# A change to a kernel

A Trainium2 kernel in raw Bass. Each change is traced through the code before it is run; then its result is given, and at the end why.

## The inputs

The reference program's inputs, by name, type and shape:

~~~text
L0_attn_hidden_states: float32 [4, 1024, 256]
L0_attn_ln_weight: float32 [256]
L0_attn_in_proj_w: float32 [1216, 256]
L0_attn_conv_w: float32 [640, 4]
L0_attn_conv_b: float32 [640]
L0_attn_dt_bias: float32 [64]
L0_attn_A_log: float32 [64]
L0_attn_D: float32 [64]
L0_attn_norm_weight: float32 [512]
L0_attn_out_proj_w: float32 [256, 512]
L0_ffn_gate_w: float32 [64, 256]
L0_ffn_experts_w1: float32 [64, 176, 256]
L0_ffn_experts_w2: float32 [64, 256, 176]
L0_ffn_shared_gate_up: float32 [704, 256]
L0_ffn_shared_down: float32 [256, 352]
~~~

## The kernel

This version passes the check below. Parts that the changes do not touch are left out, as marked.

~~~python
import numpy as np
import concourse.bass as bass
from concourse import mybir
from contextlib import ExitStack, contextmanager
F32 = mybir.dt.float32
ALU = mybir.AluOpType
ACT = mybir.ActivationFunctionType
B, T, H = 4, 1024, 256
CI, NS, NH, P = 512, 64, 64, 8
TAPS, CH = 4, 32
EPS = 1e-5
TILE = 128
NT = B * T // TILE
HALF = TILE // 2
PAIRS = B // 2
KH = H // 128
XB = CI // 128
NB = XB + 1
CT = TILE // CH
HQ = 4
HG = NH // HQ
GT = 4
NG = NT // GT
NE, EI, TOPK = 64, 176, 6
EK = EI // 2
SI = 2 * EI
SB = -(-SI // 128)
REGION = B * T + 128
BLANK = REGION // 32
# ... lines 30 to 32 left out
assert MAXT >= B * T * TOPK // 128 + NE
LEAD = 4
def done(n, back=0):
    return n + 1 + LEAD - back
def wait_alone(eng, sem, value, passed):
    eng.wait_ge(sem, value)
    eng.sem_inc(passed, 1)
@contextmanager
def loop_semaphores(nc, names):
    with ExitStack() as ctx:
        sems = {name: ctx.enter_context(nc.semaphore(name)) for name in names.split()}
        with nc.Block() as block:
            @block.vector
            def _(dve):
                for s in sems.values():
                    dve.sem_inc(s, LEAD)
        yield sems
        with nc.Block() as block:
            @block.vector
# ... lines 52 to 309 stand in the diff
             "s0 s1 decayed0 state0 decayed1 state1 "
             "y_scaled y_both y_gated y_sq out_done ms_eps rms xl attn x_loaded0 x_loaded1 pool_passed")
    with loop_semaphores(nc, names) as s, ExitStack() as ctx:
        def sb(name, shape):
# ... lines 314 to 326 stand in the diff
        v = sb("v", [128, 2, CT, HG, CH])
        m = v
# ... lines 329 to 340 stand in the diff
        pa, pb, pc, pd, pg, ph = (bank(f"bank_{k}") for k in ("xbc", "bc", "out", "x", "diag", "off"))
        ring = [bank("ring0"), bank("ring1")]
        parts = (range(0, 2), range(2, NB))
# ... lines 344 to 381 stand in the diff
                return [res["tokT"][:, bass.ds(n, 1), k, :].rearrange("p a b -> p (a b)") for k in range(KH)]
            def project_xbc(n, part):
                xt = tokens(n)
                pe.wait_ge(s[("gate", "cb_masked")[part]], done(n, 1))
                for b in parts[part]:
                    for k in range(KH):
                        last = nc.tensor.matmul(projected[b], c["w_xbc"][:, k, b * 128:(b + 1) * 128], xt[k],
                                                start=(k == 0), stop=(k == KH - 1))
                last.then_inc(s[("proj_x0", "proj_xbc")[part]], 1)
            def project_gate(n):
                xt = tokens(n)
                pe.wait_ge(s["tap0"], done(n))
                for b in range(XB):
                    for k in range(KH):
                        last = nc.tensor.matmul(pa[:, b * 128:(b + 1) * 128], c["w_gate"][:, k, b * 128:(b + 1) * 128],
                                                xt[k], start=(k == 0), stop=(k == KH - 1))
                last.then_inc(s["proj_gate"], 1)
            def turn(n, q):
                xbc = cv[:, q].rearrange("p a b c -> p a (b c)")
                pe.wait_ge(s["xbc"], done(n))
                nc.tensor.transpose(pb[:, 0:128], xbc[:, XB, :], c["ident"][:]).then_inc(s["turned_bc"], 1)
                pe.wait_ge(s["e_exp"], done(n, 1))
                for b in range(XB):
                    last = nc.tensor.transpose(pd[:, b * 128:(b + 1) * 128], xbc[:, b, :], c["ident"][:])
                last.then_inc(s["turned_x"], 1)
# ... lines 407 to 413 left out
            def decay_sums(n, q, chunks):
                pe.wait_ge(s["masked_dA"], done(n))
                for ch in chunks:
                    if ch >= 2:
                        pe.wait_ge(s[f"m{ch - 2}"], done(n))
                    else:
                        pe.wait_ge(s[f"state{ch}"], done(n, 1))
                    nc.tensor.matmul(ring[ch % 2][:], c["later"][:], v[:, q, ch].rearrange("p a b -> p (a b)"),
                                     start=True, stop=True).then_inc(s[f"d{ch}"], 1)
# ... lines 423 to 429 left out
            def within_chunks(n, q, chunks):
# ... lines 431 to 437 left out
                for ch in chunks:
                    pe.wait_ge(s[f"m{ch}"], done(n))
# ... lines 440 to 446 left out
            def states(n, q, j):
# ... lines 448 to 456 left out
                for b in range(2):
                    ch, rows = 2 * b + j, slice(CH * (2 * b + j), CH * (2 * b + j) + CH)
# ... lines 459 to 461 left out
            def project_out(n, q):
                pe.wait_ge(s["y_gated"], done(n))
                pe.wait_ge(s["attn"], done(n, 1))
                for b in range(XB):
                    last = nc.tensor.matmul(pc[:, 0:H], y[:, q, b * 128:(b + 1) * 128], c["w_out"][:, b, :],
                                            start=(b == 0), stop=(b == XB - 1))
                pe.wait_ge(s["y_sq"], done(n))
                for b in range(XB):
                    last = nc.tensor.matmul(pc[:, H:H + 1], ysq[:, q, b * 128:(b + 1) * 128], c["ones"][:, 0:1],
                                            start=(b == 0), stop=(b == XB - 1))
# ... lines 472 to 506 left out
        def _(act):
            def newest_tap(n, q):
                act.wait_ge(s["taps_halo"], done(n, 2))
                act.wait_ge(s["xbc"], done(n, 1))
                for blocks, ready, sem in zip(parts, ("proj_x0", "proj_xbc"), ("tap0", "tap1")):
                    act.wait_ge(s[ready], done(n))
                    for b in blocks:
                        src = projected[b].rearrange("p (a t) -> p a t", a=2)
                        nc.scalar.activation(xw[:, q, b, :, TAPS - 1:], src, ACT.Copy)
                        last = nc.scalar.activation(acc[:, b], src, ACT.Identity,
                                                    bias=c["conv_b"][:, b:b + 1], scale=c["conv_w"][:, b, TAPS - 1:TAPS])
# ... lines 518 to 534 left out
            def spread(n, q):
                act.wait_ge(s["x_dt"], done(n))
                act.wait_ge(s["y_diag"], done(n, 2))
                for ch in range(CT):
                    for h in range(HQ):
                        src = xdt[CH * ch:CH * ch + CH, q, :].rearrange("p (g h c) -> p g h c", h=HQ, c=P)[:, :, h, :]
# ... lines 541 to 546 left out
            def layer_input(n, q, it):
                act.wait_ge(s[f"x_loaded{q}"], 16 * it + 16 + LEAD)
                act.wait_ge(s["attn"], done(n, 2))
                nc.scalar.activation(xl[:, q], xin[:, q], ACT.Identity, bias=res["nbias"][:, bass.ds(n, 1)],
                                     scale=res["rstd"][:, bass.ds(n, 1)]).then_inc(s["xl"], 1)
# ... lines 552 to 582 left out
        def _(pool):
            def stage(n, q):
                wait_alone(pool, s["e_sum"], done(n, 2), s["pool_passed"])
                dA = res["dA"][:, bass.ds(n, 1), :].rearrange("p a b -> p (a b)")
# ... lines 587 to 589 left out
                for ch in range(CT):
                    dA = res["dAp"][:, ch, bass.ds(n, 1), :].rearrange("p a b -> p (a b)")
# ... lines 592 to 594 left out
            def rms(n, q):
                pool.wait_ge(s["ms_eps"], done(n))
                nc.gpsimd.tensor_tensor(small[:, q, 1:2], small[:, q, 0:1], c["minus_half"][:, 0:1], ALU.pow)\
                    .then_inc(s["rms"], 1)
# ... lines 599 to 693 left out
            def mean_square(n, q):
                dve.wait_ge(s["out_done"], done(n))
                nc.vector.tensor_scalar(small[:, q, 0:1], pc[:, H:H + 1], 1.0 / CI, EPS, ALU.mult, ALU.add)\
                    .then_inc(s["ms_eps"], 1)
# ... lines 698 to 700 left out
                nc.vector.scalar_tensor_tensor(res["attn"][:, bass.ds(n, 1), :].rearrange("p a b -> p (a b)"),
                                               pc[:, 0:H], small[:, q, 1:2], xl[:, q], ALU.mult, ALU.add)\
# ... lines 703 to 742 left out
def route(nc, once, c, tok, x_tiles, xm_rows, places):
# ... lines 744 to 747 left out
    with loop_semaphores(nc, names) as s, ExitStack() as ctx:
        def sb(name, shape, dt=F32):
            return ctx.enter_context(nc.sbuf_tensor(name, shape, dt))
        xin = sb("p3_x", [128, 2, GT, H])
# ... lines 752 to 754 left out
        st = sb("p3_st", [128, 2, 2, GT, 6])
        mv = sb("p3_mv", [128, 2, 2, GT, 2])
        small = sb("p3_small", [128, 2, 12, GT])
# ... lines 758 to 770 left out
        banks = [ctx.enter_context(nc.psum_tensor(f"p3_bank{k}", [128, 512], F32)) for k in range(8)]
        turn, rt, gbank, ubank, cnt = banks[0:2], banks[2], banks[3:5], banks[5:7], banks[7]
        blocks = [(b, min(128, SI - 128 * b)) for b in range(SB)]
        cleared = once("route_cleared")
        with nc.Block() as block:
            @block.vector
            def _(dve):
                nc.vector.memset(runs[:], 0.0).then_inc(cleared, 1)
                dve.wait_ge(cleared, 1)
        block = ctx.enter_context(nc.Block())
# ... lines 781 to 810 left out
            def nbias(n, q, w, a_rstd, a_nbias):
                dve.wait_ge(s[a_rstd], done(n))
                nc.vector.scalar_tensor_tensor(small[:, q, 3 * w + 2], mv[:, q, w, :, 0], -1.0, small[:, q, 3 * w + 1],
                                               ALU.mult, ALU.mult).then_inc(s[a_nbias], 1)
# ... lines 815 to 933 left out
            def rstd(n, q, w, var, rstd):
                pool.wait_ge(s[var], done(n))
                nc.gpsimd.tensor_tensor(small[:, q, 3 * w + 1], small[:, q, 3 * w], c["minus_half"][:, 0:GT], ALU.pow)\
                    .then_inc(s[rstd], 1)
# ... lines 938 to 1053 left out
                nc.tensor.matmul(cnt[:, 0:GT * NE], c["before"][:], sel[:, q].rearrange("p a b -> p (a b)"),
                                 start=True, stop=False)
# ... lines 1056 to 1081 left out
        def sb(name, shape, dt=F32):
            return ctx.enter_context(nc.sbuf_tensor(name, shape, dt))
# ... lines 1084 to 1095 left out
        ps = ctx.enter_context(nc.psum_tensor("p4_ps", [128, NE], F32))
# ... lines 1097 to 1100 left out
        block = ctx.enter_context(nc.Block())
        @block.tensor
        def _(pe):
            nc.tensor.matmul(ps[:], c["all"][:], tok["run"][:], start=True, stop=True).then_inc(counted, 1)
            for j in range(J):
                pe.wait_ge(listed_loaded[j], 16)
                nc.tensor.transpose(ps_rows[:, 128 * j:128 * j + 128], listed[:, j], c["ident"][:]).then_inc(rows_turned, 1)
# ... lines 1108 to 1157 left out
            then(nc.vector.tensor_copy(tok["rows"][:, 0:MAXT].rearrange("p (t j) -> p j t", j=J),
                                       ps_rows[:].rearrange("p (j t) -> p j t", j=J)))
        @block.gpsimd
        def _(pool):
            scatter_group(nc, tok, 1, range(GT))
            pool.wait_ge(tok["scattered"][1], 16 * GT * TOPK * (NG // 2))
            for j in range(J):
                pool.wait_ge(pages_ready, j + 1)
                pool.indirect_dma_start(listed[:, j], None, places.rearrange("(a b) o -> a (b o)", b=128),
                                        bass.IndirectOffsetOnAxis(ap=page[:, j:j + 1], axis=0)).then_inc(listed_loaded[j], 16)
        @block.scalar
        def _(act):
            act.wait_ge(experts_ready, J)
            act.dma_start(tab_dram.rearrange("(p j) -> p j", p=128), expert[:]).then_inc(experts_stored, 16)
            act.wait_ge(experts_stored, 16)
            act.dma_start(tok["tile"][:, 0:MAXT], tab_dram[None, :]).then_inc(experts_loaded, 16)
            act.wait_ge(experts_loaded, 16)
def experts(nc, once, c, tok, dram, xm_rows, y_rows):
    WIDE = 4
    x_loaded = [once(f"expert_x_loaded{q}") for q in range(WIDE)]
# ... lines 1178 to 1180 left out
    with loop_semaphores(nc, names) as s, ExitStack() as ctx:
        def sb(name, shape, dt=F32):
            return ctx.enter_context(nc.sbuf_tensor(name, shape, dt))
# ... lines 1184 to 1195 left out
        block = ctx.enter_context(nc.Block())
# ... lines 1197 to 1236 left out
            def turn(n, q, it):
                pe.wait_ge(x_loaded[q], 16 * it + 16)
                for k in range(KH):
                    last = nc.tensor.transpose(ps_x[q % 2][:, k * TILE:(k + 1) * TILE], xe[:, q, k * 128:(k + 1) * 128],
                                               c["ident"][:])
                last.then_inc(s["turned"], 1)
# ... lines 1243 to 1281 left out
        def _(dve):
            def rows(n, q):
                nc.vector.tensor_copy(idx[:, q], tok["rows"][:, bass.ds(n, 1)]).then_inc(s["rows"], 1)
            def keep_xT(n, q):
                dve.wait_ge(s["turned"], done(n))
                dve.wait_ge(s["h"], done(n, 2))
                nc.vector.tensor_copy(xT[:, q % 2], ps_x[q % 2][:, 0:KH * TILE]).then_inc(s["xT"], 1)
# ... lines 1289 to 1310 left out
        def _(act):
# ... lines 1312 to 1335 left out
def combine(nc, once, c, tok, y_rows, out):
# ... lines 1337 to 1341 left out
    with loop_semaphores(nc, names) as s, ExitStack() as ctx:
        def sb(name, shape, dt=F32):
            return ctx.enter_context(nc.sbuf_tensor(name, shape, dt))
# ... lines 1345 to 1351 left out
        res = sb("p6_res", [128, WIDE, H])
        st = sb("p6_st", [128, WIDE, 6])
        mv = sb("p6_mv", [128, WIDE, 2])
        small = sb("p6_small", [128, WIDE, 4])
        block = ctx.enter_context(nc.Block())
# ... lines 1357 to 1359 left out
        def _(pool):
# ... lines 1361 to 1366 left out
            def rstd(n, q):
                pool.wait_ge(s["var"], done(n))
                nc.gpsimd.tensor_tensor(small[:, q, 1:2], small[:, q, 0:1], c["minus_half"][:, 0:1], ALU.pow)\
                    .then_inc(s["rstd"], 1)
# ... lines 1371 to 1384 left out
        def _(dve):
            def slots(n, q):
# ... lines 1387 to 1390 left out
                for k in range(TOPK):
                    last = nc.vector.scalar_tensor_tensor(junk[:, q, k], c["expert"][:], choice[:, q, k:k + 1],
                                                          tok["shift"][:], ALU.is_equal, ALU.mult,
                                                          accum_out=shift[:, q, k:k + 1])
                last.then_inc(s["shifts"], 1)
                dve.wait_ge(s["shifts"], done(n))
                nc.vector.tensor_tensor(slot[:, q], tile_of(tok["slot"], n), shift[:, q], ALU.add).then_inc(s["slots"], 1)
            def sums(n, q, it):
                dve.wait_ge(gathered[q], 16 * TOPK * it + 16 * TOPK)
                dve.wait_ge(s["result"], done(n, WIDE))
                for k in range(TOPK):
# ... lines 1402 to 1404 left out
                    nc.vector.scalar_tensor_tensor(acc[:, q], yg[:, q, k, :], wt[:, q, k:k + 1], before,
                                                   ALU.mult, ALU.add).then_inc(s[f"sum{k}"], 1)
                dve.wait_ge(s[f"sum{TOPK - 1}"], done(n))
                nc.vector.bn_stats(st[:, q], acc[:, q]).then_inc(s["stats"], 1)
                wait_alone(dve, s["stats"], done(n), s["dve_passed"])
                nc.vector.bn_aggr(mv[:, q], st[:, q]).then_inc(s["mean_var"], 1)
                dve.wait_ge(s["mean_var"], done(n))
                nc.vector.tensor_scalar(small[:, q, 0:1], mv[:, q, 1:2], EPS, None, ALU.add).then_inc(s["var"], 1)
            def nbias(n, q):
                dve.wait_ge(s["rstd"], done(n))
                nc.vector.scalar_tensor_tensor(small[:, q, 2:3], mv[:, q, 0:1], -1.0, small[:, q, 1:2],
                                               ALU.mult, ALU.mult).then_inc(s["nbias"], 1)
            def result(n, q, it):
                dve.wait_ge(s["norm"], done(n))
                dve.wait_ge(s[f"stored{q}"], 16 * it + LEAD)
                nc.vector.tensor_tensor(res[:, q], acc[:, q], tile_of(tok["x2"], n), ALU.add).then_inc(s["result"], 1)
# ... lines 1421 to 1443 left out
        def _(act):
            with act.Fori(0, NT // WIDE) as it:
                for q in range(WIDE):
                    n = WIDE * it + q
                    act.wait_ge(s["nbias"], done(n))
                    nc.scalar.activation(acc[:, q], acc[:, q], ACT.Identity, bias=small[:, q, 2:3], scale=small[:, q, 1:2])\
                        .then_inc(s["norm"], 1)
        @block.sync
        def _(sp):
            with sp.Fori(0, NT // WIDE) as it:
                for q in range(WIDE):
                    n = WIDE * it + q
                    sp.wait_ge(s["result"], done(n))
                    sp.dma_start(tile_of(out, n), res[:, q]).then_inc(s[f"stored{q}"], 16)
            for q in range(WIDE):
                sp.wait_ge(s[f"stored{q}"], 16 * (NT // WIDE) + LEAD)
def build(nc, src, dram, out):
    xm_rows = nc.dram_tensor("xm_rows", (B * T + 128, H), F32, kind="Internal").ap()
    places = nc.dram_tensor("places", (NE * REGION, 1), F32, kind="Internal").ap()
    y_rows = nc.dram_tensor("y_rows", (MAXT * 128 + 128, H), F32, kind="Internal").ap()
    tab_dram = nc.dram_tensor("tile_table", (MAXT,), mybir.dt.int32, kind="Internal").ap()
    with ExitStack() as ctx:
        def sb(name, shape, dt=F32):
# ... lines 1467 to 1485 stand in the diff
               "zero": zero,
               "left": sb("left", [1, 1], mybir.dt.int32),
               "xm": attn, "x2": sb("x2", [128, NT, H]), "shared": sb("shared", [128, NT, H]),
               "weight": sb("weight", [128, NT, TOPK]), "slot": sb("slot", [128, NT, TOPK]),
               "choice": sb("choice", [128, NT, TOPK]), "shift": sb("shift", [128, NE]), "rows": sb("rows", [128, MAXT + 8]),
               "run": sb("run", [128, NE]), "tile": sb("tile", [1, MAXT + 4], mybir.dt.int32),
               "freed": sb("freed", [1, NE], mybir.dt.int32), "rounds": sb("rounds", [1, 1], mybir.dt.int32)}
        route(nc, once, c, tok, dram["x"], xm_rows, places)
        tables(nc, once, c, tok, places, tab_dram)
        experts(nc, once, c, tok, dram, xm_rows, y_rows)
        combine(nc, once, c, tok, y_rows, out)
def constants():
    p, l = np.arange(128)[:, None], np.arange(128)[None, :]
    same = (p // CH) == (l // CH)
    f = np.float32
    k = {"ident": np.eye(128), "ones": np.ones((128, 4)), "minus_half": np.full((128, 8), -0.5)}
    k["later"] = same & (p > l)
    k["until"] = same & (p <= l)
# ... lines 1504 to 1514 left out
def kernel(L0_attn_hidden_states, L0_attn_ln_weight, L0_attn_in_proj_w, L0_attn_conv_w, L0_attn_conv_b, L0_attn_dt_bias,
# ... lines 1516 to 1521 left out
    def rows(a):
# ... lines 1523 to 1554 left out
    src = {n: nc.dram_tensor("in_" + n, a.shape, F32, kind="ExternalInput").ap() for n, a in arrays.items()}
    dram = {n: nc.dram_tensor("in_" + n, a.shape, F32, kind="ExternalInput").ap() for n, a in big.items()}
# ... lines 1557 to 1561 left out
~~~

## The check

Each version is built for the chip and then run in the instruction-level simulator with its race detector on. The run must end, and the outputs must be finite and agree with the reference within bounds. A version can fail by a data race, a semaphore race, a deadlock, NaN or inf, wrong values, a read of memory that it has not written, or a refusal by the build. The simulator fills memory that was never written with NaN and refuses most reads of bytes that still belong to an earlier tile. The race detector takes semaphore waits and drains, with what follows from them, as order. Queue order serves between TensorE's matmuls and transposes, except in the row-tile case below; on another engine it does not order a compute instruction's write after an earlier compute instruction's read, whatever the distance. It also counts as data races, when nothing orders them, two engines on one PSUM bank and 32-partition quadrant, reads included; two matmuls from different row tiles of one tiling mode into one bank and quadrant; and two Pool instructions in which different Q7 cores both read or both write the same 16 partitions, the cores being counted from each operand's start partition. A wait on an engine's compute instruction covers its earlier compute instructions. Most reads of SBUF or PSUM bytes last written under another tensor's name are refused, padding included.

## Change 1, to the kernel above

~~~diff
--- before.py
+++ after.py
@@ -52,258 +52,277 @@
             def _(dve):
                 for s in sems.values():
                     dve.sem_clear(s)
-def load_constants(nc, sb, once, src):
-    early = ("minus_half", "ident", "ln_w", "w_dt", "dt_bias", "a_log", "later", "whole0", "whole1")
-    c = {name: sb("c_" + name, list(ap.shape), F32) for name, ap in src.items()}
-    loaded, a_exp, late_loaded = once("constants_loaded"), once("a_exp"), once("late_constants_loaded")
-    with nc.Block() as block:
+def prepare(nc, once, c, src, res, kept, x_tiles, places, xm_rows):
+    early = ("ident", "minus_half", "ln_w", "w_dt", "dt_bias", "a_log", "later", "whole0", "whole1")
+    late = ("w_xbc", "w_gate", "conv_b", "conv_w", "until32", "until32q", "until", "ones", "w_out", "norm_w", "skip")
+    later = [name for name in src if name not in early + late]
+    X = 3
+    QT = 8
+    NQ = NT // QT
+    W = QT * NH
+    names = ("early_loaded late_loaded later_loaded cleared blanked w_dt_scaled a_exp weights_scaled "
+             "stats mean_var var scale eps_var rstd nbias kept_stats normed turned kept_xT dt_done dt_kept "
+             "absolute small_exp one_more log correction correction2 softplus dA sums0 sums1 sums2 exps0 exps1 exps2 states_dt halved "
+             "permuted permuted_kept")
+    with ExitStack() as ctx:
+        def sb(name, shape):
+            return ctx.enter_context(nc.sbuf_tensor(name, shape, F32))
+        s = {name: once("p1_" + name) for name in names.split()}
+        x_loaded = [once(f"p1_x_loaded{q}") for q in range(X)]
+        xin = sb("p1_x", [128, X, GT, H])
+        xl = sb("p1_xl", [128, 2, GT, H])
+        st = sb("p1_st", [128, 2, GT, 6])
+        mv = sb("p1_mv", [128, 2, GT, 2])
+        small = sb("p1_small", [128, 2, 4, GT])
+        e = sb("p2_e", [128, NQ, W])
+        u = sb("p2_u", [128, NQ, W])
+        lg = sb("p2_l", [128, NQ, W])
+        ps_turn = [ctx.enter_context(nc.psum_tensor(f"p1_turn{q}", [128, GT * TILE], F32)) for q in range(3)]
+        ps_dt = [ctx.enter_context(nc.psum_tensor(f"p1_dt{q}", [128, GT, NH], F32)) for q in range(2)]
+        ps = [ctx.enter_context(nc.psum_tensor(f"p2_sum{k}", [128, W], F32)) for k in range(2)]
+        ps_perm = ctx.enter_context(nc.psum_tensor("p2_perm", [128, CT, QT * HG], F32))
+        block = ctx.enter_context(nc.Block())
+        def piece(name, n):
+            return res[name][:, n * QT:(n + 1) * QT, :].rearrange("p a b -> p (a b)")
+        def group(a, g):
+            return a[:, g * GT:(g + 1) * GT]
         @block.sync
         def _(sp):
-            for name in early:
-                sp.dma_start(c[name][:], src[name]).then_inc(loaded, 16)
-            sp.wait_ge(loaded, 16 * len(early))
-        @block.scalar
-        def _(act):
-            act.wait_ge(loaded, 16 * len(early))
-            nc.scalar.activation(c["a_log"][:], c["a_log"][:], ACT.Exp).then_inc(a_exp, 1)
-            act.wait_ge(a_exp, 1)
-    return c, {name: ap for name, ap in src.items() if name not in early}, late_loaded
-def norm_in(nc, c, res, x_tiles, late, late_loaded):
-    names = ("x_loaded0 x_loaded1 stats mean_var var_eps rstd nbias ln sum_sq ms_eps rms xn turned "
-             "scaled kept dt_done dt_kept kept_stats dve_passed pool_passed")
-    with loop_semaphores(nc, names) as s, ExitStack() as ctx:
-        def sb(name, shape):
-            return ctx.enter_context(nc.sbuf_tensor(name, shape, F32))
-        xin = sb("p1_x", [128, 2, GT, H])
-        xl = sb("p1_xl", [128, 2, GT, H])
-        sq = sb("p1_sq", [128, 2, GT, H])
-        st = sb("p1_st", [128, 2, GT, 6])
-        mv = sb("p1_mv", [128, 2, GT, 2])
-        small = sb("p1_small", [128, 2, 6, GT])
-        xs = sb("p1_xs", [128, 2, KH, GT * TILE])
-        ps_turn = [[ctx.enter_context(nc.psum_tensor(f"p1_turn{q}{k}", [128, GT * TILE], F32)) for k in range(KH)]
-                   for q in range(2)]
-        ps_dt = [ctx.enter_context(nc.psum_tensor(f"p1_dt{q}", [128, GT, NH], F32)) for q in range(2)]
-        block = ctx.enter_context(nc.Block())
-        @block.sync
-        def _(sp):
-            with sp.Fori(0, NG // 2) as it:
-                for q in range(2):
-                    n = 2 * it + q
-                    sp.wait_ge(s["ln"], done(n, 2))
-                    sp.dma_start(xin[:, q], x_tiles[:, bass.ds(n * GT, GT), :]).then_inc(s[f"x_loaded{q}"], 16)
-            for name, ap in late.items():
-                sp.dma_start(c[name][:], ap).then_inc(late_loaded, 16)
+            def load(g):
+                if g >= X:
+                    sp.wait_ge(s["normed"], g - X + 1)
+                sp.dma_start(xin[:, g % X], group(x_tiles, g)).then_inc(x_loaded[g % X], 16)
+            for g in range(X):
+                load(g)
+            for name in late:
+                sp.dma_start(c[name][:], src[name]).then_inc(s["late_loaded"], 16)
+            for g in range(X, NG):
+                load(g)
+            for name in later:
+                sp.dma_start(c[name][:], src[name]).then_inc(s["later_loaded"], 16)
+            parts_of_places = places.rearrange("(a p r) o -> a p (r o)", p=128, r=BLANK)
+            sp.wait_ge(s["cleared"], 1)
+            for part in parts_of_places:
+                sp.dma_start(part, kept["blank"][:]).then_inc(s["blanked"], 16)
+            sp.dma_start(xm_rows[B * T:B * T + 128, :], kept["zero"][:]).then_inc(s["blanked"], 16)
+            sp.wait_ge(s["late_loaded"], 16 * len(late))
+            sp.wait_ge(s["later_loaded"], 16 * len(later))
+            sp.wait_ge(s["blanked"], 16 * (NE * REGION // (128 * BLANK) + 1))
         @block.vector
         def _(dve):
-            def variance(n, q, it):
-                dve.wait_ge(s[f"x_loaded{q}"], 16 * it + 16 + LEAD)
+            def moments(g):
+                q = g % 2
+                dve.wait_ge(x_loaded[g % X], 16 * (g // X + 1))
+                if g >= 2:
+                    dve.wait_ge(s["normed"], g - 1)
                 for t in range(GT):
-                    last = nc.vector.bn_stats(st[:, q, t, :], xin[:, q, t, :])
+                    last = nc.vector.bn_stats(st[:, q, t, :], xin[:, g % X, t, :])
                 last.then_inc(s["stats"], 1)
-                wait_alone(dve, s["stats"], done(n), s["dve_passed"])
+                dve.wait_ge(s["stats"], g + 1)
                 for t in range(GT):
                     last = nc.vector.bn_aggr(mv[:, q, t, :], st[:, q, t, :])
                 last.then_inc(s["mean_var"], 1)
-                dve.wait_ge(s["mean_var"], done(n))
-                nc.vector.tensor_scalar(small[:, q, 0], mv[:, q, :, 1], EPS, None, ALU.add).then_inc(s["var_eps"], 1)
-            def nbias(n, q):
-                dve.wait_ge(s["rstd"], done(n))
+                dve.wait_ge(s["mean_var"], g + 1)
+                nc.vector.tensor_scalar(small[:, q, 0], mv[:, q, :, 1], 1.0 + EPS, EPS * EPS, ALU.mult, ALU.add)\
+                    .then_inc(s["var"], 1)
+                nc.vector.tensor_scalar(small[:, q, 1], mv[:, q, :, 1], EPS, None, ALU.add).then_inc(s["eps_var"], 1)
+            def biases(g):
+                q = g % 2
+                dve.wait_ge(s["scale"], g + 1)
                 nc.vector.scalar_tensor_tensor(small[:, q, 3], mv[:, q, :, 0], -1.0, small[:, q, 2],
                                                ALU.mult, ALU.mult).then_inc(s["nbias"], 1)
-                dve.wait_ge(s["nbias"], done(n))
-                nc.vector.tensor_copy(res["rstd"][:, bass.ds(n * GT, GT)], small[:, q, 2])
-                nc.vector.tensor_copy(res["nbias"][:, bass.ds(n * GT, GT)], small[:, q, 3]).then_inc(s["kept_stats"], 1)
-            def mean_square(n, q):
-                dve.wait_ge(s["sum_sq"], done(n))
-                nc.vector.tensor_scalar(small[:, q, 1], small[:, q, 4], 1.0 / H, EPS, ALU.mult, ALU.add)\
-                    .then_inc(s["ms_eps"], 1)
-            def scale(n, q):
-                dve.wait_ge(s["rms"], done(n))
-                for t in range(GT):
-                    last = nc.vector.tensor_scalar(xl[:, q, t, :], xl[:, q, t, :], small[:, q, 5, t:t + 1],
-                                                   None, ALU.mult)
-                last.then_inc(s["xn"], 1)
-            def add_bias(n, q):
-                dve.wait_ge(s["dt_done"], done(n))
-                nc.vector.tensor_tensor(res["dt"][:, bass.ds(n * GT, GT), :], ps_dt[q][:, :, :],
+                dve.wait_ge(s["rstd"], g + 1)
+                nc.vector.scalar_tensor_tensor(group(res["nbias"], g), mv[:, q, :, 0], -1.0, group(res["rstd"], g),
+                                               ALU.mult, ALU.mult).then_inc(s["kept_stats"], 1)
+            def add_bias(g):
+                dve.wait_ge(s["dt_done"], g + 1)
+                nc.vector.tensor_tensor(group(res["dt"], g), ps_dt[g % 2][:],
                                         c["dt_bias"][:, None, :].to_broadcast([128, GT, NH]),
                                         ALU.add).then_inc(s["dt_kept"], 1)
-            def group_round(n, q, it, ahead=True, behind=True):
-                mean_square(n, q)
-                if ahead:
-                    variance(n + 1, 1 - q, it)
-                scale(n, q)
-                if ahead:
-                    nbias(n + 1, 1 - q)
-                if behind:
-                    add_bias(n - 1, 1 - q)
-            variance(0, 0, 0)
-            nbias(0, 0)
-            group_round(0, 0, 0, behind=False)
-            with dve.Fori(0, NG // 2 - 1) as it:
-                group_round(2 * it + 1, 1, it + 1)
-                group_round(2 * it + 2, 0, it + 1)
-            group_round(NG - 1, 1, None, ahead=False)
-            add_bias(NG - 1, 1)
-        @block.gpsimd
-        def _(pool):
-            def rstd(n, q):
-                pool.wait_ge(s["var_eps"], done(n))
-                nc.gpsimd.tensor_tensor(small[:, q, 2], small[:, q, 0], c["minus_half"][:, 0:GT], ALU.pow)\
-                    .then_inc(s["rstd"], 1)
-            def rms(n, q):
-                pool.wait_ge(s["ms_eps"], done(n))
-                nc.gpsimd.tensor_tensor(small[:, q, 5], small[:, q, 1], c["minus_half"][:, 0:GT], ALU.pow)\
-                    .then_inc(s["rms"], 1)
-            def keep(n, q):
-                wait_alone(pool, s["scaled"], done(n), s["pool_passed"])
-                for k in range(KH):
-                    last = nc.gpsimd.tensor_copy(res["tokT"][:, bass.ds(n * GT, GT), k, :],
-                                                 xs[:, q, k, :].rearrange("p (a b) -> p a b", a=GT))
-                last.then_inc(s["kept"], 1)
-            rstd(0, 0)
-            rms(0, 0)
-            rstd(1, 1)
-            with pool.Fori(0, NG // 2 - 1) as it:
-                for q in (1, 0):
-                    n = 2 * it + 2 - q
-                    rms(n, q)
-                    rstd(n + 1, 1 - q)
-                    keep(n - 1, 1 - q)
-            rms(NG - 1, 1)
-            keep(NG - 2, 0)
-            keep(NG - 1, 1)
-        @block.scalar
-        def _(act):
-            def norm(n, q):
-                act.wait_ge(s["nbias"], done(n))
-                act.wait_ge(s["turned"], done(n, 2))
-                for t in range(GT):
-                    last = nc.scalar.activation(xl[:, q, t, :], xin[:, q, t, :], ACT.Identity,
-                                                bias=small[:, q, 3, t:t + 1], scale=small[:, q, 2, t:t + 1])
-                last.then_inc(s["ln"], 1)
-                act.wait_ge(s["ln"], done(n))
-                for t in range(GT):
-                    last = nc.scalar.activation(sq[:, q, t, :], xl[:, q, t, :], ACT.Square,
-                                                accum_out=small[:, q, 4, t:t + 1])
-                last.then_inc(s["sum_sq"], 1)
-            def scale_turned(n, q):
-                act.wait_ge(s["turned"], done(n))
-                act.wait_ge(s["kept"], done(n, 2))
-                act.wait_ge(s["dt_done"], done(n, 2))
-                for k in range(KH):
-                    last = nc.scalar.activation(xs[:, q, k, :], ps_turn[q][k][:, :], ACT.Identity,
-                                                scale=c["ln_w"][:, k:k + 1])
-                last.then_inc(s["scaled"], 1)
-            norm(0, 0)
-            norm(1, 1)
-            scale_turned(0, 0)
-            with act.Fori(0, NG // 2 - 1) as it:
-                for q in (1, 0):
-                    n = 2 * it + 2 - q
-                    norm(n + 1, 1 - q)
-                    scale_turned(n, q)
-            scale_turned(NG - 1, 1)
-        @block.tensor
-        def _(pe):
-            with pe.Fori(0, NG // 2) as it:
-                for q in range(2):
-                    n = 2 * it + q
-                    pe.wait_ge(s["xn"], done(n))
-                    pe.wait_ge(s["scaled"], done(n, 2))
-                    for k in range(KH):
-                        for t in range(GT):
-                            last = nc.tensor.transpose(ps_turn[q][k][:, t * TILE:(t + 1) * TILE],
-                                                       xl[:, q, t, k * 128:(k + 1) * 128], c["ident"][:])
-                    last.then_inc(s["turned"], 1)
-                    pe.wait_ge(s["scaled"], done(n))
-                    pe.wait_ge(s["dt_kept"], done(n, 2))
-                    for t in range(GT):
-                        for k in range(KH):
-                            last = nc.tensor.matmul(ps_dt[q][:, t, :], xs[:, q, k, t * TILE:(t + 1) * TILE],
-                                                    c["w_dt"][:, k, :], start=(k == 0), stop=(k == KH - 1))
-                    last.then_inc(s["dt_done"], 1)
-def decays(nc, c, res):
-    QT = 8
-    NQ = NT // QT
-    W = QT * NH
-    names = "absolute small_exp one_more log correction correction2 halved softplus dA sums exps states_dt permuted permuted_kept"
-    with loop_semaphores(nc, names) as s, ExitStack() as ctx:
-        def sb(name, shape):
-            return ctx.enter_context(nc.sbuf_tensor(name, shape, F32))
-        e = sb("p2_e", [128, NQ, W])
-        u = sb("p2_u", [128, NQ, W])
-        lg = sb("p2_l", [128, NQ, W])
-        ps = [ctx.enter_context(nc.psum_tensor(f"p2_sum{k}", [128, W], F32)) for k in range(3)]
-        ps_perm = [ctx.enter_context(nc.psum_tensor(f"p2_perm{k}", [128, W], F32)) for k in range(CT)]
-        block = ctx.enter_context(nc.Block())
-        def piece(name, n):
-            return res[name][:, n * QT:(n + 1) * QT, :].rearrange("p a b -> p (a b)")
-        @block.scalar
-        def _(act):
-            for n in range(NQ):
-                nc.scalar.activation(e[:, n], piece("dt", n), ACT.Abs).then_inc(s["absolute"], 1)
-            for n in range(NQ):
-                act.wait_ge(s["absolute"], done(n))
-                nc.scalar.activation(e[:, n], e[:, n], ACT.Exp, scale=-1.0).then_inc(s["small_exp"], 1)
-            for n in range(NQ):
-                act.wait_ge(s["one_more"], done(n))
-                nc.scalar.activation(lg[:, n], u[:, n], ACT.Ln).then_inc(s["log"], 1)
-            for n in range(NQ):
-                act.wait_ge(s["sums"], done(n))
-                for k, name in enumerate(("to_end", "decay0", "decay1")):
-                    last = nc.scalar.activation(piece(name, n), ps[k][:], ACT.Exp)
-                last.then_inc(s["exps"], 1)
-                act.wait_ge(s["permuted"], done(n))
-                for ch in range(CT):
-                    last = nc.scalar.activation(res["dAp"][:, ch, n * QT:(n + 1) * QT, :],
-                                                ps_perm[ch][:, 0:QT * HG].rearrange("p (a b) -> p a b", a=QT),
-                                                ACT.Copy)
-                last.then_inc(s["permuted_kept"], 1)
-        @block.vector
-        def _(dve):
-            for n in range(NQ):
-                dve.wait_ge(s["small_exp"], done(n))
+            def one_more(n):
+                dve.wait_ge(s["small_exp"], n + 1)
                 nc.vector.tensor_scalar(u[:, n], e[:, n], 1.0, None, ALU.add).then_inc(s["one_more"], 1)
-            for n in range(NQ):
+            def softplus(n):
                 z = piece("dt", n)
-                dve.wait_ge(s["log"], done(n))
-                nc.vector.scalar_tensor_tensor(u[:, n], u[:, n], -1.0, e[:, n], ALU.add, ALU.subtract).then_inc(s["correction"], 1)
-                dve.wait_ge(s["correction"], done(n))
+                dve.wait_ge(s["log"], n + 1)
+                nc.vector.scalar_tensor_tensor(u[:, n], u[:, n], -1.0, e[:, n], ALU.add, ALU.subtract)\
+                    .then_inc(s["correction"], 1)
+                dve.wait_ge(s["correction"], n + 1)
                 nc.vector.tensor_tensor(u[:, n], lg[:, n], u[:, n], ALU.subtract).then_inc(s["correction2"], 1)
-                dve.wait_ge(s["correction2"], done(n))
+                dve.wait_ge(s["correction2"], n + 1)
                 nc.vector.scalar_tensor_tensor(z, z, 0.0, u[:, n], ALU.max, ALU.add).then_inc(s["softplus"], 1)
-                dve.wait_ge(s["softplus"], done(n))
+                dve.wait_ge(s["softplus"], n + 1)
+                dve.wait_ge(s["a_exp"], 1)
                 nc.vector.scalar_tensor_tensor(res["dA"][:, n * QT:(n + 1) * QT, :], res["dt"][:, n * QT:(n + 1) * QT, :], -1.0,
                                                c["a_log"][:, None, :].to_broadcast([128, QT, NH]),
                                                ALU.mult, ALU.mult).then_inc(s["dA"], 1)
-            for n in range(NQ):
+            def fold_dt(n):
                 z = piece("dt", n)
-                dve.wait_ge(s["exps"], done(n))
+                dve.wait_ge(s["exps0"], n + 1)
                 nc.vector.scalar_tensor_tensor(piece("to_end", n), piece("to_end", n), 0.25, z, ALU.mult, ALU.mult)\
                     .then_inc(s["states_dt"], 1)
-                dve.wait_ge(s["dA"], done(n))
-                dve.wait_ge(s["states_dt"], done(n))
+                dve.wait_ge(s["dA"], n + 1)
+                dve.wait_ge(s["states_dt"], n + 1)
                 nc.vector.tensor_scalar(z, z, 0.5, None, ALU.mult).then_inc(s["halved"], 1)
+            for g in range(NG + 5):
+                if g < NG:
+                    moments(g)
+                if g == 0:
+                    dve.wait_ge(s["early_loaded"], 16 * len(early))
+                    for k in range(KH):
+                        last = nc.vector.tensor_scalar(c["w_dt"][:, k, :], c["w_dt"][:, k, :], c["ln_w"][:, k:k + 1], None,
+                                                       ALU.mult)
+                    last.then_inc(s["w_dt_scaled"], 1)
+                if 2 <= g < NG + 2:
+                    add_bias(g - 2)
+                if g >= 4 and g % 2 == 0 and g // 2 - 2 < NQ:
+                    one_more(g // 2 - 2)
+                if g < NG:
+                    biases(g)
+                if g in (7, 8):
+                    softplus(g - 7)
+                if g in (9, 10):
+                    fold_dt(g - 9)
+                if g == 11:
+                    softplus(2)
+                    softplus(3)
+                if g == 12:
+                    fold_dt(2)
+                    fold_dt(3)
+            dve.wait_ge(s["weights_scaled"], 1)
+        @block.gpsimd
+        def _(pool):
+            def powers(g):
+                q = g % 2
+                pool.wait_ge(s["var"], g + 1)
+                nc.gpsimd.tensor_tensor(small[:, q, 2], small[:, q, 0], c["minus_half"][:, 0:GT], ALU.pow)\
+                    .then_inc(s["scale"], 1)
+                pool.wait_ge(s["eps_var"], g + 1)
+                nc.gpsimd.tensor_tensor(group(res["rstd"], g), small[:, q, 1], c["minus_half"][:, 0:GT], ALU.pow)\
+                    .then_inc(s["rstd"], 1)
+            nc.gpsimd.memset(kept["blank"][:], float(B * T))
+            nc.gpsimd.memset(kept["zero"][:], 0.0).then_inc(s["cleared"], 1)
+            for name in ("xw", "state", "cx", "xbd"):
+                nc.gpsimd.memset(kept[name][:], 0.0)
+            pool.wait_ge(s["early_loaded"], 16 * len(early))
+            for g in range(NG):
+                powers(g)
+                if g == 2:
+                    pool.wait_ge(s["late_loaded"], 16 * len(late))
+                if g in (2, 3):
+                    k = g - 2
+                    for name in ("w_xbc", "w_gate"):
+                        nc.gpsimd.tensor_scalar(c[name][:, k, :], c[name][:, k, :], c["ln_w"][:, k:k + 1], None, ALU.mult)
+                if g >= 4:
+                    b = g - 4
+                    nc.gpsimd.tensor_scalar(c["w_out"][:, b, :], c["w_out"][:, b, :], c["norm_w"][:, b:b + 1], None, ALU.mult)
+                    last = nc.gpsimd.tensor_scalar(kept["skip_diag"][:, b, :], c["ident"][:], c["skip"][:, b:b + 1], 0.5,
+                                                   ALU.mult, ALU.mult)
+            last.then_inc(s["weights_scaled"], 1)
+        @block.scalar
+        def _(act):
+            def norm(g):
+                q = g % 2
+                act.wait_ge(s["nbias"], g + 1)
+                if g >= 2:
+                    act.wait_ge(s["turned"], KH * (g - 1))
+                for t in range(GT):
+                    last = nc.scalar.activation(xl[:, q, t, :], xin[:, g % X, t, :], ACT.Identity,
+                                                bias=small[:, q, 3, t:t + 1], scale=small[:, q, 2, t:t + 1])
+                last.then_inc(s["normed"], 1)
+            def keep_xT(g):
+                for k in range(KH):
+                    act.wait_ge(s["turned"], KH * g + k + 1)
+                    nc.scalar.activation(group(res["tokT"], g)[:, :, k, :],
+                                         ps_turn[(KH * g + k) % 3][:].rearrange("p (a b) -> p a b", a=GT), ACT.Copy)                        .then_inc(s["kept_xT"], 1)
+            def small_exp(n):
+                act.wait_ge(s["dt_kept"], 2 * n + 2)
+                nc.scalar.activation(e[:, n], piece("dt", n), ACT.Abs).then_inc(s["absolute"], 1)
+                act.wait_ge(s["absolute"], n + 1)
+                nc.scalar.activation(e[:, n], e[:, n], ACT.Exp, scale=-1.0).then_inc(s["small_exp"], 1)
+            def log(n):
+                act.wait_ge(s["one_more"], n + 1)
+                nc.scalar.activation(lg[:, n], u[:, n], ACT.Ln).then_inc(s["log"], 1)
+            def decay_exps(n):
+                for k, name in enumerate(("to_end", "decay0", "decay1")):
+                    act.wait_ge(s[f"sums{k}"], n + 1)
+                    nc.scalar.activation(piece(name, n), ps[(3 * n + k) % 2][:], ACT.Exp).then_inc(s[f"exps{k}"], 1)
+                act.wait_ge(s["permuted"], n + 1)
+                for ch in range(CT):
+                    last = nc.scalar.activation(res["dAp"][:, ch, n * QT:(n + 1) * QT, :],
+                                                ps_perm[:, ch].rearrange("p (a b) -> p a b", a=QT), ACT.Copy)
+                last.then_inc(s["permuted_kept"], 1)
+            for name in early:
+                act.dma_start(c[name][:], src[name]).then_inc(s["early_loaded"], 16)
+            for g in range(NG + 5):
+                if g < NG:
+                    norm(g)
+                if g == 0:
+                    act.wait_ge(s["early_loaded"], 16 * len(early))
+                    nc.scalar.activation(c["a_log"][:], c["a_log"][:], ACT.Exp).then_inc(s["a_exp"], 1)
+                if 1 <= g < NG + 1:
+                    keep_xT(g - 1)
+                if g >= 3 and g % 2 == 1 and (g - 3) // 2 < NQ:
+                    small_exp((g - 3) // 2)
+                if g in (6, 10):
+                    log((g - 6) // 2)
+                    log((g - 6) // 2 + 1)
+                if g in (8, 9):
+                    decay_exps(g - 8)
+                if g == 12:
+                    decay_exps(2)
+                    decay_exps(3)
         @block.tensor
         def _(pe):
-            for n in range(NQ):
-                pe.wait_ge(s["dA"], done(n))
-                pe.wait_ge(s["exps"], done(n, 1))
-                dA = piece("dA", n)
+            def turn(g):
+                q = g % 2
+                if g == 0:
+                    pe.wait_ge(s["early_loaded"], 16 * len(early))
+                pe.wait_ge(s["normed"], g + 1)
+                for k in range(KH):
+                    i = KH * g + k
+                    if i >= 3:
+                        pe.wait_ge(s["kept_xT"], i - 2)
+                    for t in range(GT):
+                        last = nc.tensor.transpose(ps_turn[i % 3][:, t * TILE:(t + 1) * TILE],
+                                                   xl[:, q, t, k * 128:(k + 1) * 128], c["ident"][:])
+                    last.then_inc(s["turned"], 1)
+            def dt(g):
+                pe.wait_ge(s["kept_xT"], KH * (g + 1))
+                pe.wait_ge(s["w_dt_scaled"], 1)
+                if g >= 2:
+                    pe.wait_ge(s["dt_kept"], g - 1)
+                for t in range(GT):
+                    for k in range(KH):
+                        last = nc.tensor.matmul(ps_dt[g % 2][:, t, :], res["tokT"][:, g * GT + t, k, :], c["w_dt"][:, k, :],
+                                                start=(k == 0), stop=(k == KH - 1))
+                last.then_inc(s["dt_done"], 1)
+            def decay_sums(n):
+                pe.wait_ge(s["dA"], n + 1)
                 for k, name in enumerate(("later", "whole0", "whole1")):
-                    last = nc.tensor.matmul(ps[k][:], c[name][:], dA, start=True, stop=True)
-                last.then_inc(s["sums"], 1)
-                pe.wait_ge(s["permuted_kept"], done(n, 1))
+                    i = 3 * n + k
+                    if i >= 2:
+                        pe.wait_ge(s[f"exps{(i - 2) % 3}"], (i - 2) // 3 + 1)
+                    nc.tensor.matmul(ps[i % 2][:], c[name][:], piece("dA", n), start=True, stop=True).then_inc(s[f"sums{k}"], 1)
+                if n:
+                    pe.wait_ge(s["permuted_kept"], n)
                 for ch in range(CT):
-                    rows = slice(CH * ch, CH * ch + CH)
                     for h in range(HQ):
-                        src = res["dA"][rows, n * QT:(n + 1) * QT, :].rearrange("p a (g h) -> p a g h", h=HQ)[:, :, :, h]
-                        last = nc.tensor.matmul(ps_perm[ch][CH * h:CH * h + CH, 0:QT * HG], c["ident"][rows, rows], src,
+                        dA = res["dA"][:, n * QT:(n + 1) * QT, :].rearrange("p a (g h) -> p a g h", h=HQ)[:, :, :, h]
+                        last = nc.tensor.matmul(ps_perm[CH * h:CH * h + CH, ch, :], c["ident"][:, CH * ch:CH * ch + CH], dA,
                                                 start=True, stop=True)
                 last.then_inc(s["permuted"], 1)
-def scan(nc, once, c, res, x_tiles, late, late_loaded, blank, zero, places, xm_rows):
+            for g in range(NG + 4):
+                if g < NG:
+                    turn(g)
+                if 1 <= g < NG + 1:
+                    dt(g - 1)
+                if g in (7, 8):
+                    decay_sums(g - 7)
+                if g == 11:
+                    decay_sums(2)
+                    decay_sums(3)
+def scan(nc, c, res, kept, x_tiles):
     names = ("proj_x0 proj_xbc proj_gate tap0 tap0_older0 tap0_older1 conv0 tap1 tap1_older0 tap1_older1 conv taps_halo conv_tanh xbc gate_tanh gate turned_x turned_bc moved_bc b_kept "
              "cb_done cb_masked masked_dA stage_dA "
              "d0 d1 d2 d3 e0 e1 e2 e3 m0 m1 m2 m3 x_dt x_dec spread y_diag e_sum e_exp y_off0 y_off1 "
@@ -314,13 +333,13 @@
             return ctx.enter_context(nc.sbuf_tensor(name, shape, F32))
         def bank(name):
             return ctx.enter_context(nc.psum_tensor(name, [128, 512], F32))
-        xw = sb("xw", [128, 2, NB, 2, TAPS - 1 + HALF])
+        xw = kept["xw"]
         acc = sb("acc", [128, NB, 2, HALF])
         th = sb("th", [128, NB, TILE])
         cv = sb("cv", [128, 2, NB, 2, HALF])
         gate = sb("gate", [128, 2, CI])
         gth = gate
-        cx = sb("cx", [128, 2, 2, 2, CH])
+        cx = kept["cx"]
         brep = sb("brep", [128, 2, 2, HQ, CH])
         bn = sb("bn", [128, 2, NS])
         cbm = sb("cbm", [128, 2, CT, CH])
@@ -329,12 +348,12 @@
         dst = sb("dst", [128, 2, CI])
         xdt = sb("xdt", [128, 2, CI])
         xdec = sb("xdec", [128, 2, CI])
-        xbd = sb("xbd", [128, 2, CT, HG, HQ * P])
+        xbd = kept["xbd"]
         et = sb("et", [128, 2, CI])
-        state = sb("state", [128, 2, CI])
+        state = kept["state"]
         y = sb("y", [128, 2, CI])
         ysq = et
-        skip_diag = sb("skip_diag", [128, XB, 128])
+        skip_diag = kept["skip_diag"]
         xin = sb("xin", [128, 2, H])
         xl = sb("xl", [128, 2, H])
         small = sb("small", [128, 2, 4])
@@ -344,38 +363,14 @@
         projected = [pa[:, 0:128], pa[:, 128:256], pb[:, 128:256], pb[:, 256:384], pb[:, 0:128]]
         cb = pb[:, 0:TILE].rearrange("p (b j l) -> p b j l", b=2, j=2)
         off = ph[:].rearrange("p (k b j l) -> p k b j l", k=XB, b=2, j=2)
-        cleared, scaled, blanked = once("scan_cleared"), once("weights_scaled"), once("places_blanked")
-        with nc.Block() as block:
-            @block.vector
-            def _(dve):
-                nc.vector.memset(xw[:], 0.0)
-                nc.vector.memset(state[:], 0.0)
-                nc.vector.memset(cx[:], 0.0)
-                nc.vector.memset(blank[:], float(B * T))
-                nc.vector.memset(zero[:], 0.0)
-                nc.vector.memset(xbd[:], 0.0).then_inc(cleared, 1)
-                dve.wait_ge(late_loaded, 16 * len(late))
-                for b in range(XB):
-                    nc.vector.tensor_scalar(c["w_out"][:, b, :], c["w_out"][:, b, :],
-                                            c["norm_w"][:, b:b + 1], None, ALU.mult)
-                    last = nc.vector.tensor_scalar(skip_diag[:, b, :], c["ident"][:], c["skip"][:, b:b + 1], 0.5,
-                                                   ALU.mult, ALU.mult)
-                last.then_inc(scaled, 1)
-                dve.wait_ge(cleared, 1)
-                dve.wait_ge(scaled, 1)
         block = ctx.enter_context(nc.Block())
         @block.sync
         def _(sp):
-            parts_of_places = places.rearrange("(a p r) o -> a p (r o)", p=128, r=BLANK)
-            for part in parts_of_places:
-                sp.dma_start(part, blank[:]).then_inc(blanked, 16)
-            sp.dma_start(xm_rows[B * T:B * T + 128, :], zero[:]).then_inc(blanked, 16)
             with sp.Fori(0, NT // 2) as it:
                 for q in range(2):
                     n = 2 * it + q
                     sp.wait_ge(s["xl"], done(n, 2))
                     sp.dma_start(xin[:, q], x_tiles[:, bass.ds(n, 1), :].rearrange("p a b -> p (a b)")).then_inc(s[f"x_loaded{q}"], 16)
-            sp.wait_ge(blanked, 16 * (NE * REGION // (128 * BLANK) + 1))
         @block.tensor
         def _(pe):
             def tokens(n):
@@ -1467,19 +1462,21 @@
             return ctx.enter_context(nc.sbuf_tensor(name, shape, dt))
         def once(name):
             return ctx.enter_context(nc.semaphore(name))
-        c, late, late_loaded = load_constants(nc, sb, once, src)
+        c = {name: sb("c_" + name, list(ap.shape)) for name, ap in src.items()}
         tokT = sb("tokT", [128, NT, KH, TILE])
         attn = tokT[:].rearrange("p n k t -> p n (k t)")
-        blank, zero = sb("blank", [128, BLANK]), sb("zero", [128, H])
+        zero = sb("zero", [128, H])
         with ExitStack() as inner:
-            res = {"tokT": tokT, "attn": attn}
+            res, kept = {"tokT": tokT, "attn": attn}, {"zero": zero}
             for name, shape in (("rstd", [128, NT]), ("nbias", [128, NT]), ("dt", [128, NT, NH]), ("dA", [128, NT, NH]),
                                 ("to_end", [128, NT, NH]), ("decay0", [128, NT, NH]), ("decay1", [128, NT, NH]),
                                 ("dAp", [128, CT, NT, HG])):
                 res[name] = inner.enter_context(nc.sbuf_tensor("r_" + name, shape, F32))
-            norm_in(nc, c, res, dram["x"], late, late_loaded)
-            decays(nc, c, res)
-            scan(nc, once, c, res, dram["x"], late, late_loaded, blank, zero, places, xm_rows)
+            for name, shape in (("blank", [128, BLANK]), ("xw", [128, 2, NB, 2, TAPS - 1 + HALF]), ("cx", [128, 2, 2, 2, CH]),
+                                ("xbd", [128, 2, CT, HG, HQ * P]), ("state", [128, 2, CI]), ("skip_diag", [128, XB, 128])):
+                kept[name] = inner.enter_context(nc.sbuf_tensor(name, shape, F32))
+            prepare(nc, once, c, src, res, kept, dram["x"], places, xm_rows)
+            scan(nc, c, res, kept, dram["x"])
         tok = {"places": places, "scatter_to": sb("scatter_to", [128, 2, GT, TOPK], mybir.dt.uint32),
                "own": sb("own", [128, 2, GT]),
                "scattered": [once(f"scattered{q}") for q in range(2)],
~~~

### Trace

1. The diff, hunk by hunk.
 - `load_constants`, `norm_in` and `decays` become one unrolled `prepare`. It uses plain counters `p1_*` from `once`, `xin` in 3 slots, and PSUM `ps_turn` ×3, `ps_dt` ×2, `ps` ×2 and `ps_perm` ×1.
 - `ln_w` is folded into `w_dt`, `w_xbc` and `w_gate`. LN and RMS become one scale.
 - `scan` takes `xw`, `cx`, `xbd`, `state` and `skip_diag` from `kept`. Its clearing block and its `blanked` DMAs go.
 - `build` allocates `c` and `kept`, and moves `blank` inside.

2. Constants: NT=32, NG=8, GT=4, KH=2, NQ=4, W=512, CT=4, HG=16. PSUM is 3+2+2+1 = 8 banks, with `ps_perm` 4·128 fp32 = 2 KiB. Could the two 1 KiB `ps_dt` share a bank? The old code let PE write `ps_dt[q]` while `add_bias(n - 1)` read the other, with only `dt_kept` two back between them. Its clean check implies separate banks.

3. SBUF bytes per partition in `prepare`. `xin` 12288, `xl` 8192, `e`/`u`/`lg` 24576 and small items 384 make 45440. The printed scan buffers outside `kept` (`v` 16384, five of 4096, `gate`, `cv`, `acc`, `th`, `xin`, `xl`, `brep` and others) exceed that. The scan total is unchanged by the move, so `prepare` is not the peak.

4. Arithmetic. LN then RMS gives 1/sqrt(var+eps) · 1/sqrt(var/(var+eps)+eps) = 1/sqrt(var(1+eps)+eps²), which is `1.0 + EPS, EPS * EPS`. The `rstd` kept for `layer_input` is still (var+EPS)^-0.5. `tokT` is now unscaled; its readers `project_xbc` and `project_gate` use weights multiplied by `ln_w[:, k]`, and `dt` uses the scaled `w_dt`. The values agree.

5. Loads. `load(g)` for g=3 waits `normed` ≥ 1, for g=7 ≥ 5, so slot g%3 has been normalized. Does `normed` cover DVE's `bn_stats` read? `norm` waits `nbias`, which follows it on DVE. `x_loaded` waits are 16, 32, 48, and the next DMA into a slot cannot start before the previous wait passed. The sums `early_loaded` (144) and `late_loaded` (176) are waited only in full.

6. Slots q=g%2 on DVE and Pool. Does `bn_aggr` for g overwrite `mv[q]` while the second `biases(g-2)` operation reads it? `normed` does not cover that read, since `kept_stats` comes after `nbias`. The line `dve.wait_ge(s["stats"], g + 1)` waits on a later DVE instruction, and that covers the earlier ones. `small[q,0]` and `[q,3]` are rewritten after `normed` ≥ g-1. `small[q,1]` is protected by DVE's own `rstd` wait, and `small[q,2]` on Pool by `var`, which DVE issues after those.

7. PE and ACT. `norm(2)` waits `turned` 2, freeing `xl[0]`; `norm(7)` waits 12. `turn` index i waits `kept_xT` ≥ i-2, so i=3 needs copy 0 and i=15 needs copy 12, the last use of the bank. `dt(g)` waits `kept_xT` 2(g+1) and `dt_kept` g-1. Every bank passes between PE and its reader by a semaphore.

8. Is there a cycle in the early trips? DVE g=2 runs `add_bias(0)` before `biases(2)`. `dt(0)` stands in PE g=1 after `turn(1)`, which needs `normed` 2 and `kept_xT` 1 and 2, all from ACT g≤1. At g=3, `add_bias(1)` needs `dt(1)` after `turn(2)`, hence `norm(2)` and `keep_xT(1)` from ACT g=2, which need only `biases(2)`. ACT g=3 `small_exp(0)` needs `dt_kept` 2, given in DVE g=3. The middle trips repeat this.

9. The tail.
 - `one_more` runs at g=4,6,8,10 after `small_exp` at 3,5,7,9. `log` at 6 has two `one_more`, at 10 four.
 - `softplus(0)` at DVE 7 follows. PE g=7 finishes `turn(7)` and `dt(6)` before `decay_sums(0)`, whose third sum needs `exps0` from ACT g=8; that only needs `turned` 16 first.
 - PE g=8 `dt(7)` feeds `add_bias(7)` at DVE 9 before `fold_dt(0)`. ACT g=9 `small_exp(3)` needs `dt_kept` 8, already given.
 - The last trips are DVE 12, ACT 12, PE 11, and all four pieces are handled.

10. The `ps` ring: i=2 waits `exps0` ≥ 1, i=3 `exps1` ≥ 1, i=5 `exps0` ≥ 2, i=11 `exps0` ≥ 4. Each names the reader of i-2. `fold_dt` rewrites `to_end` after `exps0`, and halves `dt` after `dA` and `states_dt`.

11. `ps_perm`: are the row tiles mixed in one bank? The operands are `ident[:, CH*ch:...]` and all 128 rows of `dA`, so there is one row tile and column tiles at 32h. The Trainium skill's PSUM page permits different column tiles in one bank on disjoint partitions. Each `start=True` clears bits, not data, and nothing accumulates across matmuls here. ACT reads after `permuted`; PE rewrites after `permuted_kept` ≥ n. The values equal the old 32-row selection.

12. In-place weights. `w_dt` is scaled on DVE after `early_loaded`, and PE waits `w_dt_scaled`. Pool scales `w_xbc`/`w_gate` at g=2,3 and `w_out`/`skip_diag` at g=4..7 after `late_loaded`; the operands are all SBUF. DVE's last wait is `weights_scaled`, set by the last Pool operation, which covers the memsets too. SP's DMA of `blank` follows `cleared`, whose memset stands after that of `blank`.

13. Removed waits. The scan's `blanked`, `cleared` and `scaled` waits now stand in `prepare`, before its block closes. The old `decays` also left `permuted_kept` and `halved` unwaited before `scan`, so the closing of a block carried that order.

14. `wait_alone` before `bn_aggr` became a plain wait with a constant value. Its reason is not printed; loop-register values are the old use. Semaphores: 39+3 now persist, and `scan` adds about 60, against the 256 on the core, of which some are reserved; the later phases' lists are unseen. The names in `late` such as `until32` are in omitted lines.

15. No line yields an unordered access, a cycle or a wrong value. The riskiest access is `bn_aggr` over `mv[q]` after the late `kept_stats` read, closed by `dve.wait_ge(s["stats"], g + 1)`. What remains is a possible build refusal from unseen lines. The forecast is a pass.

Verdict before the run: it passes the check (chance of passing: 84 in 100).

### Result

The version passed the check. It also gave the right result on a Trainium2 chip.

## Why change 1 passed

A near version failed with a data race:

~~~text
RaceCondition: Single-core race (core 0)
WRITE(p1_small) without proper synchronization with prior op READ(p1_small) which is Activation instruction #10, but this WRITE is only synchronized with Activation instructions through #0.
Prior Instruction I-401 : ACT Activation wait:S[p1_nbias]>=1 out=[dt.float32@p1_xl_set:[[2048, 128], [1, 256]]] in=[dt.float32@p1_x_set:[[3072, 128], [1, 256]], dt.float32@p1_small_set+12:[[32, 128], [1, 1]], dt.float32@p1_small_set+8:[[32, 128], [1, 1]], 0] func=ActivationFunctionType.Identity 
[cut]
~~~

From that version to this one (the hunks that bear on the fault; 7 others are left out):

~~~diff
--- before.py
+++ after.py
@@ -116,5 +115,5 @@
                 dve.wait_ge(x_loaded[g % X], 16 * (g // X + 1))
                 if g >= 2:
-                    dve.wait_ge(s["kept_stats"], g - 1)
+                    dve.wait_ge(s["normed"], g - 1)
                 for t in range(GT):
                     last = nc.vector.bn_stats(st[:, q, t, :], xin[:, g % X, t, :])
~~~

The change could most easily have broken where `small[:, q]` is reused two groups later. `norm(0)` on ACT reads `small[:, 0, 3]` as bias and `small[:, 0, 2]` as scale. `powers(2)` on Pool rewrites the scale, and `biases(2)` on DVE rewrites the bias.

The line that keeps this right is `dve.wait_ge(s["normed"], g - 1)` in `moments`. At g=2 it asks for `normed` ≥ 1, which the last activation of `norm(0)` raises. DVE raises `var` after that wait and Pool waits for `var`, so Pool's write is ordered behind ACT's read too.

The near version waited there for `kept_stats` instead. That semaphore follows DVE's and Pool's own work and says nothing about `norm`. Its message shows this: the prior read is an ACT activation with `wait:S[p1_nbias]>=1` and operands at `p1_small_set+12` and `+8`, which are the bias and scale of group 0. The write was synchronized with ACT only through #0. The message does not name the writer. In the order printed here it is likely Pool's scale for group 2: `biases(2)` on DVE stands after `add_bias(0)`, whose wait for `dt_done` already follows `normed` ≥ 1 through PE.

The rule comes from the check: only semaphore waits, drains and what follows from them order two engines. The same run's other differing lines were not shown to fail.

The trace in hindsight. Step 6 decided it: "`small[q,0]` and `[q,3]` are rewritten after `normed` ≥ g-1", with `small[q,2]` held through `var`.

Step 8 is false in "which need only `biases(2)`": `norm(2)` also waits for `turned` ≥ 2, and `keep_xT(1)` for `turned` ≥ 3 and 4. `turn(0)` and `turn(1)` supply those, so no cycle follows. Step 9's "that only needs `turned` 16 first" likewise leaves out `sums0` ≥ 1, which `decay_sums(0)` raises before it waits for `exps0`.

Step 15 named `bn_aggr` over `mv[q]` as riskiest; the near version's run points to `small`.

Step 2's separate `ps_dt` banks were inferred from the old kernel's clean check. Step 14 left semaphore totals and constant names to unseen lines, and step 13 inferred the order at a block's close. The pass settles these for the simulator, and the separate chip run gave the right result.

To carry over. When a double-buffered scratch tile is reused in an unrolled multi-engine pipeline, check that the reuse wait names a semaphore raised by the tile's last reader on another engine, or one raised behind a wait for that reader, and follow that wait on to every engine that rewrites the tile.
